# Moving the gating of the scan output by silu(z) from the Vector engine to a Scalar copy plus a Pool multiply

A Trainium2 kernel in raw Bass, reviewed for correctness before it was run.

## The reference

~~~python
import numpy as np
import jax
import jax.numpy as jnp
def _softmax(x, axis=-1):
    return jax.nn.softmax(x, axis=axis)
def _gelu(x):
    return jax.nn.gelu(x, approximate=True)
def _silu(x):
    return jax.nn.silu(x)
def _sigmoid(x):
    return jax.nn.sigmoid(x)
def _layernorm(x, axis=-1, eps=1e-05):
    m = jnp.mean(x, axis=axis, keepdims=True)
    v = jnp.var(x, axis=axis, keepdims=True)
    return (x - m) / jnp.sqrt(v + eps)
def _scatter_add(tgt, idx, src, axis=0):
    return tgt.at[idx].add(src)
def _segment_sum(src, seg, n):
    return jax.ops.segment_sum(src, seg, n)
kernel_name = 'mk_metaformer_d1_conv_nchw1024_r2_1088f7'
def setup_inputs(seed: int=0):
    np.random.seed(seed)
    _w = jnp.asarray
    def _rec_inputs():
        import jax
        import jax.numpy as jnp
        _gk = jax.random.key(seed)
        x = -0.0006537 + 1.001 * jax.random.normal(jax.random.fold_in(_gk, 1), (4, 512, 24, 24), jnp.float32)
        return x
    x = _rec_inputs()
    def _L0_conv_setup():
        import jax, jax.numpy as jnp
        import numpy as np
        DIM = 512
        R = 2
        D_MODEL = DIM // (R * R)
        D_INNER = 2 * D_MODEL
        D_STATE = 16
        D_CONV = 4
        DT_RANK = (D_MODEL + 15) // 16
        NUM_TOKENS = 1
        def pixel_shuffle(x, r):
            B, C, H, W = x.shape
            c = C // (r * r)
            x = x.reshape(B, c, r, r, H, W)
            x = x.transpose(0, 1, 4, 2, 5, 3)
            return x.reshape(B, c, H * r, W * r)
        def pixel_unshuffle(x, r):
            B, C, Hr, Wr = x.shape
            H, W = (Hr // r, Wr // r)
            x = x.reshape(B, C, H, r, W, r)
            x = x.transpose(0, 1, 3, 5, 2, 4)
            return x.reshape(B, C * r * r, H, W)
        def mamba_block(seq, in_proj_w, conv_w, conv_b, x_proj_w, dt_proj_w, dt_proj_b, A_log, D, out_proj_w):
            B, L, _ = seq.shape
            xz = jnp.einsum('bld,ed->ble', seq, in_proj_w)
            u, z = jnp.split(xz, 2, axis=-1)
            up = jnp.pad(u, ((0, 0), (D_CONV - 1, 0), (0, 0)))
            u = sum((up[:, k:k + L, :] * conv_w[:, k] for k in range(D_CONV))) + conv_b
            u = jax.nn.silu(u)
            x_dbl = jnp.einsum('bld,ed->ble', u, x_proj_w)
            dt, Bm, Cm = jnp.split(x_dbl, [DT_RANK, DT_RANK + D_STATE], axis=-1)
            dt = jax.nn.softplus(jnp.einsum('blr,dr->bld', dt, dt_proj_w) + dt_proj_b)
            A = -jnp.exp(A_log)
            def step(h, inputs):
                dt_t, B_t, C_t, u_t = inputs
                dA = jnp.exp(dt_t[:, :, None] * A)
                h = dA * h + (dt_t * u_t)[:, :, None] * B_t[:, None, :]
                y = jnp.einsum('bdn,bn->bd', h, C_t)
                return (h, y)
            h0 = jnp.zeros((B, D_INNER, D_STATE), dtype=seq.dtype)
            xs = (dt.transpose(1, 0, 2), Bm.transpose(1, 0, 2), Cm.transpose(1, 0, 2), u.transpose(1, 0, 2))
            _, ys = jax.lax.scan(step, h0, xs)
            y = ys.transpose(1, 0, 2) + u * D
            y = y * jax.nn.silu(z)
            return jnp.einsum('bld,ed->ble', y, out_proj_w)
        key = jax.random.key(seed)
        ks = jax.random.split(key, 12)
        s = lambda k, shape, scale=0.02: jax.random.normal(k, shape, dtype=jnp.float32) * scale
        inp = {'x': jax.random.normal(ks[0], (4, DIM, 24, 24), dtype=jnp.float32), 'global_token': jnp.zeros((1, NUM_TOKENS, D_MODEL), dtype=jnp.float32), 'in_proj_w': s(ks[1], (2 * D_INNER, D_MODEL)), 'conv_w': s(ks[2], (D_INNER, D_CONV), 0.1), 'conv_b': jnp.zeros((D_INNER,), dtype=jnp.float32), 'x_proj_w': s(ks[3], (DT_RANK + 2 * D_STATE, D_INNER)), 'dt_proj_w': s(ks[4], (D_INNER, DT_RANK), 0.1), 'dt_proj_b': jax.random.uniform(ks[5], (D_INNER,), dtype=jnp.float32, minval=-4.0, maxval=-2.0), 'A_log': jnp.log(jnp.broadcast_to(jnp.arange(1, D_STATE + 1, dtype=jnp.float32), (D_INNER, D_STATE))), 'D': jnp.ones((D_INNER,), dtype=jnp.float32), 'out_proj_w': s(ks[6], (D_MODEL, D_INNER))}
        return inp
    _L0_conv_all = _L0_conv_setup()
    _L0_conv_in = {k: v for k, v in _L0_conv_all.items() if k in ('global_token', 'in_proj_w', 'conv_w', 'conv_b', 'x_proj_w', 'dt_proj_w', 'dt_proj_b', 'A_log', 'D', 'out_proj_w')}
    del _L0_conv_all
    def _L0_ffn_setup():
        import jax, jax.numpy as jnp
        import numpy as np
        B, S, H = (2, 512, 512)
        E, K, I = (8, 2, 1024)
        NUM_SHARED = 1
        NORM_TOPK = True
        def _moe_forward(x, gate_w, w1, w2, w3, sw1, sw2, sw3):
            Bq, Sq, Hq = x.shape
            xf = x.reshape(-1, Hq)
            scores = jax.nn.softmax(xf @ gate_w.T, axis=-1)
            topk_w, topk_idx = jax.lax.top_k(scores, K)
            if NORM_TOPK:
                topk_w = topk_w / (jnp.sum(topk_w, axis=-1, keepdims=True) + 1e-20)
            combine = jnp.sum(jax.nn.one_hot(topk_idx, E, dtype=xf.dtype) * topk_w[..., None], axis=1)
            h1 = jnp.einsum('th,ehi->tei', xf, w1)
            h3 = jnp.einsum('th,ehi->tei', xf, w3)
            act = jax.nn.silu(h1) * h3
            y = jnp.einsum('tei,te,eih->th', act, combine, w2)
            s1 = jnp.einsum('th,nhi->tni', xf, sw1)
            s3 = jnp.einsum('th,nhi->tni', xf, sw3)
            shared = jnp.einsum('tni,nih->th', jax.nn.silu(s1) * s3, sw2) / NUM_SHARED
            return (y + shared).reshape(Bq, Sq, Hq)
        key = jax.random.key(seed)
        ks = jax.random.split(key, 8)
        s_h = 1.0 / np.sqrt(H)
        s_i = 1.0 / np.sqrt(I)
        return {'x': jax.random.normal(ks[0], (B, S, H), jnp.float32), 'gate_w': jax.random.normal(ks[1], (E, H), jnp.float32) * s_h, 'w1': jax.random.normal(ks[2], (E, H, I), jnp.float32) * s_h, 'w2': jax.random.normal(ks[3], (E, I, H), jnp.float32) * s_i, 'w3': jax.random.normal(ks[4], (E, H, I), jnp.float32) * s_h, 'sw1': jax.random.normal(ks[5], (NUM_SHARED, H, I), jnp.float32) * s_h, 'sw2': jax.random.normal(ks[6], (NUM_SHARED, I, H), jnp.float32) * s_i, 'sw3': jax.random.normal(ks[7], (NUM_SHARED, H, I), jnp.float32) * s_h}
    _L0_ffn_all = _L0_ffn_setup()
    _L0_ffn_in = {k: v for k, v in _L0_ffn_all.items() if k in ('gate_w', 'w1', 'w2', 'w3', 'sw1', 'sw2', 'sw3')}
    del _L0_ffn_all
    return {'x': x, 'L0_conv_global_token': _L0_conv_in['global_token'], 'L0_conv_in_proj_w': _L0_conv_in['in_proj_w'], 'L0_conv_conv_w': _L0_conv_in['conv_w'], 'L0_conv_conv_b': _L0_conv_in['conv_b'], 'L0_conv_x_proj_w': _L0_conv_in['x_proj_w'], 'L0_conv_dt_proj_w': _L0_conv_in['dt_proj_w'], 'L0_conv_dt_proj_b': _L0_conv_in['dt_proj_b'], 'L0_conv_A_log': _L0_conv_in['A_log'], 'L0_conv_D': _L0_conv_in['D'], 'L0_conv_out_proj_w': _L0_conv_in['out_proj_w'], 'L0_ffn_gate_w': _L0_ffn_in['gate_w'], 'L0_ffn_w1': _L0_ffn_in['w1'], 'L0_ffn_w2': _L0_ffn_in['w2'], 'L0_ffn_w3': _L0_ffn_in['w3'], 'L0_ffn_sw1': _L0_ffn_in['sw1'], 'L0_ffn_sw2': _L0_ffn_in['sw2'], 'L0_ffn_sw3': _L0_ffn_in['sw3']}
def reference(x, L0_conv_global_token, L0_conv_in_proj_w, L0_conv_conv_w, L0_conv_conv_b, L0_conv_x_proj_w, L0_conv_dt_proj_w, L0_conv_dt_proj_b, L0_conv_A_log, L0_conv_D, L0_conv_out_proj_w, L0_ffn_gate_w, L0_ffn_w1, L0_ffn_w2, L0_ffn_w3, L0_ffn_sw1, L0_ffn_sw2, L0_ffn_sw3):
    import jax
    import jax.numpy as jnp
    def _L0_conv_ref(x, global_token, in_proj_w, conv_w, conv_b, x_proj_w, dt_proj_w, dt_proj_b, A_log, D, out_proj_w):
        import jax, jax.numpy as jnp
        import numpy as np
        DIM = 512
        R = 2
        D_MODEL = DIM // (R * R)
        D_INNER = 2 * D_MODEL
        D_STATE = 16
        D_CONV = 4
        DT_RANK = (D_MODEL + 15) // 16
        NUM_TOKENS = 1
        def pixel_shuffle(x, r):
            B, C, H, W = x.shape
            c = C // (r * r)
            x = x.reshape(B, c, r, r, H, W)
            x = x.transpose(0, 1, 4, 2, 5, 3)
            return x.reshape(B, c, H * r, W * r)
        def pixel_unshuffle(x, r):
            B, C, Hr, Wr = x.shape
            H, W = (Hr // r, Wr // r)
            x = x.reshape(B, C, H, r, W, r)
            x = x.transpose(0, 1, 3, 5, 2, 4)
            return x.reshape(B, C * r * r, H, W)
        def mamba_block(seq, in_proj_w, conv_w, conv_b, x_proj_w, dt_proj_w, dt_proj_b, A_log, D, out_proj_w):
            B, L, _ = seq.shape
            xz = jnp.einsum('bld,ed->ble', seq, in_proj_w)
            u, z = jnp.split(xz, 2, axis=-1)
            up = jnp.pad(u, ((0, 0), (D_CONV - 1, 0), (0, 0)))
            u = sum((up[:, k:k + L, :] * conv_w[:, k] for k in range(D_CONV))) + conv_b
            u = jax.nn.silu(u)
            x_dbl = jnp.einsum('bld,ed->ble', u, x_proj_w)
            dt, Bm, Cm = jnp.split(x_dbl, [DT_RANK, DT_RANK + D_STATE], axis=-1)
            dt = jax.nn.softplus(jnp.einsum('blr,dr->bld', dt, dt_proj_w) + dt_proj_b)
            A = -jnp.exp(A_log)
            def step(h, inputs):
                dt_t, B_t, C_t, u_t = inputs
                dA = jnp.exp(dt_t[:, :, None] * A)
                h = dA * h + (dt_t * u_t)[:, :, None] * B_t[:, None, :]
                y = jnp.einsum('bdn,bn->bd', h, C_t)
                return (h, y)
            h0 = jnp.zeros((B, D_INNER, D_STATE), dtype=seq.dtype)
            xs = (dt.transpose(1, 0, 2), Bm.transpose(1, 0, 2), Cm.transpose(1, 0, 2), u.transpose(1, 0, 2))
            _, ys = jax.lax.scan(step, h0, xs)
            y = ys.transpose(1, 0, 2) + u * D
            y = y * jax.nn.silu(z)
            return jnp.einsum('bld,ed->ble', y, out_proj_w)
        B, C, H, W = x.shape
        xs = pixel_shuffle(x, R)
        seq = xs.reshape(B, D_MODEL, -1).transpose(0, 2, 1)
        tok = jnp.broadcast_to(global_token, (B, NUM_TOKENS, D_MODEL))
        seq = jnp.concatenate([tok, seq], axis=1)
        seq = mamba_block(seq, in_proj_w, conv_w, conv_b, x_proj_w, dt_proj_w, dt_proj_b, A_log, D, out_proj_w)
        seq = seq[:, -H * W * R * R:, :]
        out = seq.reshape(B, H * R, W * R, D_MODEL).transpose(0, 3, 1, 2)
        return pixel_unshuffle(out, R)
    def _L0_ffn_ref(x, gate_w, w1, w2, w3, sw1, sw2, sw3):
        import jax, jax.numpy as jnp
        import numpy as np
        B, S, H = (2, 512, 512)
        E, K, I = (8, 2, 1024)
        NUM_SHARED = 1
        NORM_TOPK = True
        def _moe_forward(x, gate_w, w1, w2, w3, sw1, sw2, sw3):
            Bq, Sq, Hq = x.shape
            xf = x.reshape(-1, Hq)
            scores = jax.nn.softmax(xf @ gate_w.T, axis=-1)
            topk_w, topk_idx = jax.lax.top_k(scores, K)
            if NORM_TOPK:
                topk_w = topk_w / (jnp.sum(topk_w, axis=-1, keepdims=True) + 1e-20)
            combine = jnp.sum(jax.nn.one_hot(topk_idx, E, dtype=xf.dtype) * topk_w[..., None], axis=1)
            h1 = jnp.einsum('th,ehi->tei', xf, w1)
            h3 = jnp.einsum('th,ehi->tei', xf, w3)
            act = jax.nn.silu(h1) * h3
            y = jnp.einsum('tei,te,eih->th', act, combine, w2)
            s1 = jnp.einsum('th,nhi->tni', xf, sw1)
            s3 = jnp.einsum('th,nhi->tni', xf, sw3)
            shared = jnp.einsum('tni,nih->th', jax.nn.silu(s1) * s3, sw2) / NUM_SHARED
            return (y + shared).reshape(Bq, Sq, Hq)
        return _moe_forward(x, gate_w, w1, w2, w3, sw1, sw2, sw3)
    def _gn(v, G=32, eps=1e-05):
        B_, C_, H_, W_ = v.shape
        g = v.reshape(B_, G, C_ // G, H_, W_)
        m = jnp.mean(g, axis=(2, 3, 4), keepdims=True)
        s = jnp.var(g, axis=(2, 3, 4), keepdims=True)
        return ((g - m) / jnp.sqrt(s + eps)).reshape(v.shape)
    def _ln_c(v, eps=1e-06):
        m = jnp.mean(v, axis=1, keepdims=True)
        s = jnp.var(v, axis=1, keepdims=True)
        return (v - m) / jnp.sqrt(s + eps)
    def _ln_t(v, eps=1e-05):
        m = jnp.mean(v, axis=-1, keepdims=True)
        s = jnp.var(v, axis=-1, keepdims=True)
        return (v - m) / jnp.sqrt(s + eps)
    def _to_tokens(v):
        B_, C_, H_, W_ = v.shape
        return v.reshape(B_, C_, H_ * W_).transpose(0, 2, 1)
    def _from_tokens(t, like):
        B_, C_, H_, W_ = like.shape
        return t.transpose(0, 2, 1).reshape(B_, C_, H_, W_)
    x = x + _L0_conv_ref(_ln_c(x), L0_conv_global_token, L0_conv_in_proj_w, L0_conv_conv_w, L0_conv_conv_b, L0_conv_x_proj_w, L0_conv_dt_proj_w, L0_conv_dt_proj_b, L0_conv_A_log, L0_conv_D, L0_conv_out_proj_w)
    t = _to_tokens(x)
    t = t + _L0_ffn_ref(_ln_t(t), L0_ffn_gate_w, L0_ffn_w1, L0_ffn_w2, L0_ffn_w3, L0_ffn_sw1, L0_ffn_sw2, L0_ffn_sw3)
    x = _from_tokens(t, x)
    return x
_drawn_inputs = setup_inputs
def setup_inputs(seed=0):
    import zlib
    import numpy as np
    out = dict(_drawn_inputs(seed))
    spreads = {'L0_conv_global_token': (0.0, 2.0),
     'L0_conv_conv_b': (0.0, 0.696),
     'L0_conv_D': (1.0, 0.6)}
    factors = {'L0_conv_in_proj_w': 6.539,
     'L0_conv_conv_w': 8.0,
     'L0_conv_x_proj_w': 8.0,
     'L0_conv_dt_proj_w': 8.0,
     'L0_conv_dt_proj_b': 8.0,
     'L0_conv_A_log': 8.0,
     'L0_conv_out_proj_w': 5.062,
     'L0_ffn_gate_w': 8.0,
     'L0_ffn_w1': 8.0,
     'L0_ffn_w2': 8.0,
     'L0_ffn_w3': 8.0,
     'L0_ffn_sw1': 8.0,
     'L0_ffn_sw2': 8.0,
     'L0_ffn_sw3': 8.0}
    for name, (base, spread) in spreads.items():
        noise = np.random.default_rng([zlib.crc32(name.encode()), seed]).standard_normal(out[name].shape)
        drawn = base * np.exp(spread * noise) if base else spread * noise
        out[name] = jnp.asarray(drawn.astype(out[name].dtype))
    for name, factor in factors.items():
        out[name] = (out[name] * factor).astype(out[name].dtype)
    return out
~~~

## The kernel before

This version passed the check below.

Parts that the change does not touch are left out, as marked.

~~~python
import concourse.bass as bass
from concourse import mybir
from contextlib import ExitStack
def kernel_body(nc, x, token, in_w, conv_w, conv_b, xp_w, dtp_w, dtp_b,
                                     A_log, D_skip, out_w, gate_w, w1, w2, w3, sw1, sw2, sw3, out):
    fp32, bf16, i32 = mybir.dt.float32, mybir.dt.bfloat16, mybir.dt.int32
    ALU, ACT, AX = mybir.AluOpType, mybir.ActivationFunctionType, mybir.AxisListType
    ds = bass.ds
    P = 128
    B, C, H, W = x.shape
    R = 2
    RR = R * R
    PIX = H * W
    HALF = in_w.shape[0] // 2 // P
    NS = A_log.shape[1]
    RANK = dtp_w.shape[1]
    TAPS = conv_w.shape[1]
    HIST = TAPS - 1
    JC = 6
    HC = H // JC
    CP = HC * W
    T = CP * RR
    NCH = B * JC
    BC = 2 * NS
    E = gate_w.shape[0]
    I = w1.shape[2]
    IK = I // P
    TOK = B * PIX
    RTT = (2 * TOK + E * (P - 1)) // P
    GC = 3
    GT = GC * CP
    NG = NCH // GC
    PH = 8
    WRING = 3
    BATCH = 3
    LGRP = NG - 2
    SETW = 3 * I * RR
    EPS_C, EPS_T = 1e-6, 1e-5
    AHEAD = 6
    HRING = 6
    RING = 4
    NPAIR = NS // 2
    RK = 3 * BC
    NQ = 4
    DS = P // NQ
    NJ = HALF * P // DS
    NPH = NS // 2
    SETUP = 8
    TOKEN_DONE = SETUP + 20
    R_CHOSEN = 33
    xrows = nc.dram_tensor("xrows", (TOK + P, C), fp32, kind="Internal").ap()
    crows = nc.dram_tensor("crows", (2, NS, T), fp32, kind="Internal").ap()
    dtd = nc.dram_tensor("dtd", (2, 2, HALF * P, T), fp32, kind="Internal").ap()
    yrows = nc.dram_tensor("yrows", (TOK + P, C), fp32, kind="Internal").ap()
    wsd = nc.dram_tensor("wsd", (3 * PH, P, RR * P), fp32, kind="Internal").ap()
    ctx = ExitStack()
    with ctx:
        def sb(name, shape, dt=fp32):
            return ctx.enter_context(nc.sbuf_tensor(name, shape, dt))
        def sem(name):
            return ctx.enter_context(nc.semaphore(name))
        X = sb("X", [P, B * RR, PIX])
        WALL = sb("WALL", [P, 2 * SETW])
# ... lines 64 to 100 left out
        XA = sb("XA", [P, 2 * RR * GT + PH * GT])
        XN = [XA[:, k * RR * GT:(k + 1) * RR * GT].rearrange("p (r q) -> p r q", r=RR) for k in range(2)]
# ... lines 103 to 110 left out
        z = [zz[:, k * HALF * T:(k + 1) * HALF * T].rearrange("p (h t) -> p h t", h=HALF) for k in range(2)]
        yd = sb("yd", [P, HALF, T])
        seq = [sb(f"seq{k}", [P, HIST + T]) for k in range(2)]
        S = [sb(f"S{k}", [3 * BC, T], bf16) for k in range(2)]
# ... lines 115 to 152 left out
        pair = [ctx.enter_context(nc.psum_tensor(f"pair{k}", [P, 2, 512], fp32)) for k in range(3)]
        single = [ctx.enter_context(nc.psum_tensor(f"single{k}", [P, 512], fp32)) for k in range(2)]
        bank = [pair[k // 2][:, k % 2, :] for k in range(6)] + [single[k][:, :] for k in range(2)]
        Yt, Dt = bank[0], pair[2]
        Bb = [bank[2], bank[3]]
        M0, M1, M2 = bank[6], bank[7], bank[1]
        STAT = T
        E1 = M2[:, CP:CP + GT]
        EE = [E1, bank[3][:, CP:CP + GT]]
# ... lines 162 to 185 left out
        f_u, f_zc = sem("f_u_silu"), sem("f_z_copied")
        f_z = sem("f_z_silu")
        f_bcps, f_dtps = sem("f_bc_in_psum"), sem("f_dt_in_psum")
        f_hi, f_res, f_mid, f_lo = (sem("f_bc_" + n) for n in "hi residue mid lo".split())
# ... lines 190 to 196 left out
        m_B = sem("m_B_in_psum")
        m_dA = sem("m_dA")
        m_C = [sem("m_C_loaded" + str(r)) for r in range(2)]
        m_dts, m_dtus = sem("m_dt_stored"), sem("m_dtu_stored")
        m_dtR = [sem("m_dt_spread" + str(h)) for h in range(HALF)]
        m_dtuR = [sem("m_dtu_spread" + str(h)) for h in range(HALF)]
        f_cr, f_cst = sem("f_c_rows_copied"), sem("f_c_rows_stored")
        m_dBu0, m_dBu = sem("m_dBu_half0"), sem("m_dBu")
        m_h0, m_h = sem("m_h_half0_scanned"), sem("m_h_scanned")
        m_hC, m_carry = sem("m_hC"), sem("m_carry_pair_copied")
        m_du = sem("m_D_u_added")
        m_y = sem("m_y_added")
        b_yd, b_ops, b_x = (sem("b_" + n) for n in "gated out_in_psum residual".split())
        b_mean, b_cen, b_sq, b_var, b_ln, b_rsq = (sem("b_" + n) for n in
                                                   "mean centred squared var ln rsqrt".split())
        b_st = sem("b_variance_copied")
        b_y2 = sem("b_rsqrt_squared")
        b_nw = sem("b_newton_step")
        b_xn = sem("b_normalised")
        b_tr, b_rows, b_lps, b_log = (sem("b_" + n) for n in
                                      "transposed rows_copied logits_in_psum logits".split())
        b_out = [sem("b_rows_stored0"), sem("b_rows_stored1")]
        r_ch = sem("routing_step")
        r_exp = sem("r_exp")
        r_ps = sem("r_counts_in_psum")
# ... lines 222 to 253 left out
        HOT_AT = ((1536, 2944), (0, 3072))
# ... lines 255 to 258 left out
        NLOAD = [0]
        NCONST = 9
# ... lines 261 to 282 left out
        PIECE_AT = ((-4, -2, 0, 2, 4, 6, 8, 10), (-2, 0, 2, 4, 6, 8, 10, 12), (-2, -1, 2, 3, 6, 7, 9, 10))
        FETCH_AT = ((0, 0, 1, 2, 3, 4, 6, 7), (0, 1, 2, 3, 4, 5, 7, 8), (0, 0, 2, 3, 4, 5, 6, 7))
        H1_OUT = (3, 5, 7, 9, 11, 13, 15, 17)
        GATED_AT = (0, 2, 4, 6, 8, 10, 12, 14)
        Y_OUT = (1, 5, 9, 12)
# ... lines 288 to 295 left out
        def _(sp):
# ... lines 297 to 342 left out
            def load_batch(n):
                first = BATCH * n % (3 * PH)
                sp.dma_start(wr2[:, n % 4, :, :, :].rearrange("p n k m -> p n (k m)"),
                             wsd[first:first + BATCH].rearrange("s p m -> p s m")).then_inc(e_w2[n % 4], 16)
            def store_c(g, k, loads):
                after(sp, m_C[k], 16 * NQ * loads)
# ... lines 349 to 371 left out
            def spread_dt(g, k, h):
                sp.wait_ge(m_dts, 16 * (HALF * g + h + 1))
                sp.sem_inc(s_sp_passed, 1)
                after(sp, m_dA, NS * (g - 1) + (h + 1) * NPH)
                spread_rows(dtR, k, 0, h, m_dtR[h])
            def spread_dtu(g, k, h):
                sp.wait_ge(m_dtus, 16 * (HALF * g + h + 1))
                sp.sem_inc(s_sp_passed, 1)
                after(sp, m_dBu, NS * (g - 1) + (h + 1) * NPH)
                spread_rows(dtuR, k, 1, h, m_dtuR[h])
            def store_rows(g, k):
# ... lines 383 to 389 left out
            for h in range(HALF):
                store_dtu(0, 0, h)
                spread_dtu(0, 0, h)
            def batch(b, first, last):
                for j in range(JC):
                    g, k = b * JC + j, j % 2
                    front = not (last and j == JC - 1)
                    def weights(at):
                        for q in range(PH):
                            if FETCH_AT[j % GC][q] == at and not first and not (last and j == JC - 1 and q + WRING >= PH):
                                next_piece(b, j, q)
                    if front:
# ... lines 402 to 406 left out
                    weights(2)
                    if not (first and j < 3):
                        store_rows(g - 3, 1 - k)
                    weights(3)
# ... lines 411 to 421 left out
                    if front:
                        spread_dt(g + 1, 1 - k, 1)
                        store_dtu(g + 1, 1 - k, 1)
                    if first and j < 4:
                        pieces_of_shared(j)
                    if first and 0 < j < 5:
                        zero_rows(5 * (j - 1), min(5 * j, TOK // P + 1))
                    if first and j == 4:
                        sp.wait_ge(s_wsd, 16 * (2 * PH + 1))
                        for n in range(WRING):
# ... lines 432 to 444 left out
            sp.wait_ge(m_carry, NPAIR * NCH - HRING // 2)
            sp.wait_ge(m_y, NPH * NCH)
            first_set = list(weights_of(1, WS1))
            for n in range(4, 2 * PH):
# ... lines 449 to 481 left out
        def _(pool):
# ... lines 483 to 553 left out
                pool.wait_ge(f_nw, 3 * g + 3)
                after(pool, f_zps, 2 * (g - 1))
                pool.wait_ge(f_cen, g + 1)
                sview = seq[k][:, HIST:].rearrange("p (h a w e) -> p a e h w", h=HC, a=R, w=W)
                cview = cen.rearrange("p (a e) (h w) -> p a e h w", a=R, h=HC)
                rview = st[:, 3, :].rearrange("p (h w) -> p h w", h=HC).unsqueeze(1).to_broadcast([P, R, HC, W])
                for a in range(R):
                    done = pool.tensor_tensor(sview[:, a], cview[:, a], rview, ALU.mult)
                done.then_inc(f_seq, 1)
            def low_part(g, k):
                pool.wait_ge(f_mid, g + 1)
                pool.tensor_tensor(S[k][0:BC, :], Rm[0:BC, :], S[k][0:BC, :], ALU.subtract).then_inc(f_lo, 1)
            def normalise(g, j):
                pool.wait_ge(b_nw, 3 * g + 3)
                pool.tensor_tensor(xn(j), xn(j), st2[:, 3, :].unsqueeze(1).to_broadcast([P, RR, CP]),
                                   ALU.mult).then_inc(b_xn, 1)
            def centre(b, j, mean, mc_sem, copied, done, dst, free, count):
                pool.wait_ge(mc_sem, copied)
                after(pool, free, count)
                on_a_count()
                pool.tensor_tensor(dst, xchunk(b, j), mean[:, :].unsqueeze(1).to_broadcast([P, RR, CP]),
                                   ALU.subtract).then_inc(done, 1)
            def front_centre(g, b, j):
                centre(b, j, mcp, f_mc, g - 1, f_cen, cen, f_seq, g)
            def back_centre(g, b, j):
# ... lines 579 to 588 left out
            sequence(1, 1)
            low_part(0, 0)
            front_centre(2, 0, 2)
            for n in range(NS):
                softplus_tail(n, 0, 0)
            def batch(b, first, last):
                for j in range(JC):
                    g, k = b * JC + j, j % 2
                    front = not (last and j == JC - 1)
                    front1 = not (last and j >= JC - 2)
                    front0 = not (last and j >= JC - 3)
                    late = not (first and j < 2)
                    lb, lj = (b if j >= 2 else b - 1), (j - 2) % JC
                    for n in range(NS):
                        i = NS * g + n
                        m = n % RING
                        pool.wait_ge(m_h, i + 1)
                        if n == 0:
                            pool.wait_ge(m_C[k], 16 * NQ * (b * (JC // 2) + j // 2 + 1))
                        after(pool, m_y, NPH * g + (n - RING) // 2 + 1)
                        pool.tensor_tensor(hC[m], hs[:, (NS * j + n) % HRING, :, :],
                                           Cs[k][:, n % NPH // 2, :].unsqueeze(1).to_broadcast([P, HALF, T]),
                                           ALU.mult).then_inc(m_hC, 1)
                        if front1 and n == 1:
                            newton(g + 2, st, f_st, f_y2, f_nw)
                        if front1 and n == 2:
                            history(g + 2, k, j == JC - 2)
                            sequence(g + 2, k)
                        if front and n == 9:
                            low_part(g + 1, 1 - k)
                        if front:
                            softplus_tail(n, g + 1, 1 - k)
                        if late and n == 6:
                            back_centre(g - 2, lb, lj)
                        if front0 and n == 10:
                            front_centre(g + 3, b if j < JC - 3 else b + 1, (j + 3) % JC)
                        if late and n == 14:
                            newton(g - 2, st2, b_st, b_y2, b_nw)
                        if late and n == 15:
                            normalise(g - 2, lj)
            batches(pool, batch)
            pool.wait_ge(m_h, NS * NCH)
            back_centre(NCH - 2, B - 1, JC - 2)
            newton(NCH - 2, st2, b_st, b_y2, b_nw)
            normalise(NCH - 2, JC - 2)
            back_centre(NCH - 1, B - 1, JC - 1)
            newton(NCH - 1, st2, b_st, b_y2, b_nw)
            normalise(NCH - 1, JC - 1)
            pool.wait_ge(r_idx, 1)
            pool.wait_ge(s_zero, 16 * 5)
            pool.wait_ge(m_du, HALF * NCH)
            pool.wait_ge(b_out[0], 16 * (NCH // 2))
            pool.wait_ge(b_out[1], 16 * (NCH // 2))
            def gather(t, k):
# ... lines 643 to 672 left out
        def _(sc):
# ... lines 674 to 686 left out
            def z_copy(g, r, h):
                sc.wait_ge(f_zps, 2 * g + h + 1)
                if h == 0:
                    after(sc, b_yd, 2 * (g - 1))
                nsc.activation(z[r][:, h, :], M1[:, 0:T], ACT.Copy).then_inc(f_zc, 1)
            def silu_z(g, r):
                sc.wait_ge(f_zc, 2 * g + 2)
                nsc.activation(z[r][:, :, :], z[r][:, :, :], ACT.Silu).then_inc(f_z, 1)
            def bc_hi(g, k):
                sc.wait_ge(f_bcps, g + 1)
                after(sc, m_B, NPH * (g - 1))
                after(sc, f_dtps, 2 * g)
                nsc.activation(dtr[:, :], M0[RK:RK + RANK, 0:T], ACT.Copy).then_inc(f_rank, 1)
                nsc.activation(S[k][:, :], M0[0:3 * BC, 0:T], ACT.Copy).then_inc(f_hi, 1)
                after(sc, f_cst, 16 * g)
                nsc.activation(bcrow[:, :], M0[0:BC, 0:T], ACT.Copy).then_inc(f_cr, 1)
            def bc_mid(g, k):
                sc.wait_ge(f_res, g + 1)
                nsc.activation(S[k][0:2 * BC, :], Rm[:, :], ACT.Copy).then_inc(f_mid, 1)
            def abs_relu(g, h):
                if h == 1:
# ... lines 708 to 712 left out
            def exps(g):
# ... lines 714 to 721 left out
                sc.wait_ge(f_one, g + 1)
                nsc.activation(onex[:, :, :], onex[:, :, :], ACT.Copy, bias=-1.0).then_inc(f_e1, 1)
                exp_and_ln()
            def square(g, cen_done, sq_done, src, dst, var_done):
# ... lines 726 to 739 left out
                rsqrt(g, st2, b_st, b_ln, b_rsq, b_y2, b_xn, g)
            def mean_copy(g, dst, ps, mean_sem, mc_sem, cen_sem):
                sc.wait_ge(mean_sem, g + 1)
                after(sc, cen_sem, g)
                nsc.activation(dst[:, :], ps, ACT.Copy).then_inc(mc_sem, 1)
            def out_copy(g, b, j):
                sc.wait_ge(b_ops, g + 1)
                ov = M0[:, 0:T].rearrange("p (h a w e) -> p a e h w", h=HC, a=R, w=W)
                for a in range(R):
                    xv = X[:, ds(b * RR + a * R, R), j * CP:(j + 1) * CP].rearrange("p e (h w) -> p e h w", h=HC)
                    done = nsc.activation(xv, ov[:, a], ACT.Copy)
                done.then_inc(b_x, 1)
            def rows_copy(g, k, ps):
                sc.wait_ge(b_tr, g + 1)
                after(sc, b_out[1 - k], (g + k) * 8)
                nsc.activation(rows[:, :], ps[0:CP, :], ACT.Copy).then_inc(b_rows, 1)
            def logits(g, ps):
                sc.wait_ge(b_lps, g + 1)
                dst = Lg[:, g, :] if isinstance(g, int) else Lg[:, ds(g, 1), :].rearrange("p a e -> p (a e)")
                nsc.activation(dst, ps[0:CP, 0:E], ACT.Copy).then_inc(b_log, 1)
            def h1_copy(G, q, ps):
                sc.wait_ge(e_ps, 3 * PH * G + q + 1)
                nsc.activation(act8[:, q, :], ps, ACT.Copy).then_inc(e_h1, 1)
            def shared_silu(G):
                sc.wait_ge(e_h1, PH * (G + 1))
                nsc.activation(act8[:, :, :], act8[:, :, :], ACT.Silu).then_inc(e_sil, 1)
            def y_to_x(G, b, half, r, ps):
                sc.wait_ge(e_ps, 3 * PH * G + 2 * PH + 2 * r + 2)
                nsc.activation(xgroup(b, half, r), ps, ACT.Copy).then_inc(e_y, 1)
            def carry_pair(g, j, q):
                i = NS * g + 2 * q
                s = (NS * j + 2 * q) % HRING
                sc.wait_ge(m_h, i + 2)
                nsc.activation(carry[:, 2 * q:2 * q + 2, :], hs[:, s:s + 2, :, T - 1], ACT.Copy).then_inc(m_carry, 1)
            sc.wait_ge(s_setup, SETUP + 1)
            for h in range(HALF):
                nsc.activation(u[1][:, h, 0:1], M0[:, h:h + 1], ACT.Silu, bias=cb[:, h:h + 1])\
                   .then_inc(s_setup, 1)
            sc.wait_ge(s_setup, SETUP + 4)
            nsc.activation(S[1][:, 0:1], M0[0:3 * BC, 4:5], ACT.Copy)
            nsc.activation(dtr[:, 0:1], M0[RK:RK + RANK, 4:5], ACT.Copy).then_inc(s_setup, 1)
            sc.wait_ge(s_setup, SETUP + 6)
            nsc.activation(S[1][0:2 * BC, 0:1], Rm[:, 0:1], ACT.Copy).then_inc(s_setup, 1)
            sc.wait_ge(s_setup, SETUP + 9)
            for h in range(HALF):
# ... lines 785 to 807 left out
            def batch(b, first, last):
                for j in range(JC):
# ... lines 810 to 812 left out
                    front0 = not (last and j >= JC - 3)
                    late = not (first and j < 2)
                    behind = not (first and j == 0)
                    late3 = not (first and j < 3)
                    bb, bj = (b if j else b - 1), (j - 1) % JC
                    lj = (j - 2) % JC
                    for n in range(NS):
                        i = NS * g + n
                        h, q, c = n // NPH, n % NPH // 2, 2 * (n % 2)
                        if q == 0 and c == 0:
                            sc.wait_ge(m_dtR[h], 16 * NQ * (g + 1))
# ... lines 824 to 828 left out
                        if n % 2 == 0:
                            if n >= HRING:
                                carry_pair(g, j, (n - HRING) // 2)
                            elif not (first and j == 0):
                                carry_pair(g - 1, (j - 1) % JC, (n + NS - HRING) // 2)
                        if front1 and n == 1:
                            square(g + 2, f_cen, f_sq, cen, sq, f_var)
                        if not first:
                            G, phase = group_of(b, j), j % GC
                            for q in range(PH):
                                if phase == H1_OUT[q] // NS and n == H1_OUT[q] % NS:
                                    h1_copy(G, q, E1)
                        if n == 2:
                            if front:
                                silu_u(g + 1, 1 - k)
                            silu_z(g, k)
                            if not first and j % GC == 1:
                                shared_silu(group_of(b, j))
                            exp_and_ln()
                        if front and n == 4:
                            bc_hi(g + 1, 1 - k)
                        if front and n == 5:
                            abs_relu(g + 1, 1)
                        if front1 and n == 6:
                            front_rsqrt(g + 2)
                        if late3 and n == 7:
                            rows_copy(g - 3, 1 - k, M1)
                        if front and n == 7:
                            abs_relu(g + 1, 0)
                            exps(g + 1)
                        if front and n == 8:
                            bc_mid(g + 1, 1 - k)
                        if front and n == 12:
                            z_copy(g + 1, (j + 1) % 2, 0)
                        if front and n == 14:
                            z_copy(g + 1, (j + 1) % 2, 1)
                        if n == 10:
                            if late:
# ... lines 867 to 870 left out
                                mean_copy(g - 2, mcp2, M1[:, STAT:STAT + CP], b_mean, b_mc, b_cen)
                        if late and n == 14:
                            square(g - 2, b_cen, b_sq, xn(lj), sq2, b_var)
                        if n == 11:
                            if behind:
                                out_copy(g - 1, bb, bj)
                            if front0:
                                mean_copy(g + 3, mcp, M0[:, STAT:STAT + CP], f_mean, f_mc, f_cen)
                        if late3 and n == 3:
                            back_rsqrt(g - 3)
            batches(sc, batch)
            L0, L1 = LGRP, LGRP + 1
            back_rsqrt(NCH - 3)
            sc.wait_ge(b_mean, NCH - 1)
            logits(NCH - 3, bank[5])
            mean_copy(NCH - 2, mcp2, bank[5][:, STAT:STAT + CP], b_mean, b_mc, b_cen)
            h1_copy(L0, 0, EE[0])
            out_copy(NCH - 1, B - 1, JC - 1)
            square(NCH - 2, b_cen, b_sq, xn(JC - 2), sq2, b_var)
            h1_copy(L0, 1, EE[1])
            mean_copy(NCH - 1, mcp2, M0[:, STAT:STAT + CP], b_mean, b_mc, b_cen)
            back_rsqrt(NCH - 2)
            rows_copy(NCH - 3, 1, bank[4])
            h1_copy(L0, 2, EE[0])
            square(NCH - 1, b_cen, b_sq, xn(JC - 1), sq2, b_var)
# ... lines 896 to 915 left out
            def xT_copy(t, k):
                sc.wait_ge(t_xps, t + 1)
                nsc.activation(xT[k].rearrange("p r t -> p (r t)"), bank[4][:, :], ACT.Copy).then_inc(t_xT, 1)
            def silu(t, q):
                sc.wait_ge(t_h, 2 * t + q + 1)
# ... lines 921 to 923 left out
            def y_copy(t, k):
                sc.wait_ge(t_yps, t + 2)
                if not (isinstance(t, int) and t < 2):
                    sc.wait_ge(t_add[k], (t - k) * 8)
                nsc.activation(yout[k], bank[7][:, :], ACT.Copy).then_inc(t_y, 1)
            def tile(t, k, behind=True, ahead=True):
                silu(t, 0)
                silu(t, 1)
                if ahead:
                    xT_copy(t + 1, 1 - k)
                if behind:
                    y_copy(t - 1, 1 - k)
            sc.wait_ge(b_yd, 2 * NCH)
            sc.wait_ge(m_dtus, 16 * HALF * NCH)
            xT_copy(0, 0)
            tile(0, 0, behind=False)
            tile(1, 1)
            tile(2, 0)
# ... lines 942 to 948 left out
        def _(v):
# ... lines 950 to 1000 left out
            def centre(g, b, j, mean_sem, done, dst, ps, free, count):
                v.wait_ge(mean_sem, g + 1)
                after(v, free, count)
                nv.tensor_tensor(dst, xchunk(b, j), ps.unsqueeze(1).to_broadcast([P, RR, CP]),
                                 ALU.subtract).then_inc(done, 1)
            def residue(g, k):
                v.wait_ge(f_hi, g + 1)
                v.wait_ge(f_cr, g + 1)
                v.wait_ge(f_rank, g + 1)
                after(v, f_mid, g)
                after(v, f_lo, g)
                nv.tensor_tensor(Rm[:, :], M0[0:2 * BC, 0:T], S[k][0:2 * BC, :], ALU.subtract).then_inc(f_res, 1)
            def gate_y(g, r, h):
                v.wait_ge(m_y, NPH * g + (h + 1) * (NPH // 2))
                v.wait_ge(f_z, g + 1)
                after(v, b_ops, g)
                nv.tensor_tensor(yd[:, h, :], Yt[:, 0:T], z[r][:, h, :], ALU.mult).then_inc(b_yd, 1)
            def shared_gate(G, q, ps):
                v.wait_ge(e_sil, G + 1)
                v.wait_ge(e_ps, 3 * PH * G + PH + q + 1)
                nv.tensor_tensor(act8[:, q, :], act8[:, q, :], ps, ALU.mult).then_inc(e_act, 1)
            v.wait_ge(s_setup, TOKEN_DONE)
            v.wait_ge(s_x0, 16)
            for g in range(2):
                centre(g, 0, g, f_mean, f_cen, cen, bank[g][:, 0:CP], f_seq, g)
                front_variance(g, bank[2 + g][:, 0:CP])
            v.wait_ge(s_w2, 16)
            for r in range(RR):
                last = nv.tensor_copy(w2p[:, r * IK * P:(r + 1) * IK * P].rearrange("p (k m) -> p k m", k=IK),
# ... lines 1030 to 1033 left out
            def batch(b, first, last):
                for j in range(JC):
# ... lines 1036 to 1038 left out
                    front0 = not (last and j >= JC - 3)
                    late = not (first and j < 2)
                    behind = not (first and j == 0)
                    bb, bj = (b if j else b - 1), (j - 1) % JC
                    for n in range(NS):
                        i = NS * g + n
                        m = (NS * j + n) % HRING
                        h, ph, c = n // NPH, n // 2, 2 * (n % 2)
                        Bq = Bb[ph % 2]
                        stat = Bq[:, STAT:STAT + CP]
                        if n % 2 == 0:
                            v.wait_ge(m_B, NPH * g + ph + 1)
                        if front1 and n == 0:
                            front_variance(g + 2, stat)
                        if late and n == 14:
                            back_variance(g - 2, stat)
                        if n % NPH == 0:
                            v.wait_ge(m_dtuR[h], 16 * NQ * (g + 1))
                        dBu = (Dt[:, 0, 0:T], Dt[:, 1, 0:T])
                        after(v, m_h0, i)
                        nv.tensor_tensor(dBu[0], dtuR[:, h * NQ + c, :], Bq[:, 0:T], ALU.mult).then_inc(m_dBu0, 1)
                        after(v, m_h, i)
                        nv.tensor_tensor(dBu[1], dtuR[:, h * NQ + c + 1, :], Bq[:, 0:T], ALU.mult).then_inc(m_dBu, 1)
                        if front and n == 1:
                            residue(g + 1, 1 - k)
                        if behind and n == 3:
                            gate_y(g - 1, 1 - k, 1)
                        if n == 11:
                            gate_y(g, k, 0)
                        if not first and j % GC == 1 and n in GATED_AT:
                            shared_gate(group_of(b, j), GATED_AT.index(n), E1)
                        if not first and j % GC == 2 and n in Y_OUT:
                            r = Y_OUT.index(n)
                            v.wait_ge(e_ps, 3 * PH * group_of(b, j) + 2 * PH + 2 * r + 2)
                            xv = xgroup(b - 1, j // GC, r)
                            nv.tensor_tensor(xv, xv, E1, ALU.add).then_inc(e_y, 1)
                        v.wait_ge(m_dA, i + 1)
                        after(v, m_hC, i - HRING + 1)
                        after(v, m_carry, NPAIR * g + (n - HRING) // 2 + 1)
                        for e in range(2):
                            init = (h0 if j == 0 else carry)[:, n, e:e + 1]
                            v.wait_ge((m_dBu0, m_dBu)[e], i + 1)
                            scan = nv.tensor_tensor_scan(hs[:, m, e, :], dA[(NS * j + n) % AHEAD][:, e, :],
                                                         dBu[e], init, ALU.mult, ALU.add)
                            scan.then_inc((m_h0, m_h)[e], 1)
            batches(v, batch)
            gate_y(NCH - 1, 1, 1)
            back_variance(NCH - 2, M1[:, 0:CP])
            back_variance(NCH - 1, bank[2][:, 0:CP])
            step = [0]
            def link(ins):
                step[0] += 1
                ins.then_inc(r_ch, 1)
                v.wait_ge(r_ch, step[0])
            Lv = Lg[:, :, :]
            ge, eg = "p (g e) -> p g e", "p (e g) -> p e g"
            q0, q1, q2, q3, q4, q5 = rt
            def g3(t):
                return t.rearrange(ge, e=E)
# ... lines 1098 to 1244 left out
        def _(pe):
# ... lines 1246 to 1328 left out
            def out_product(g, b, j):
                pe.wait_ge(b_yd, 2 * (g + 1))
                after(pe, b_x, g)
                ov = M0[:, 0:T].rearrange("p (h a w e) -> p a h w e", h=HC, a=R, w=W)
                for h in range(HALF):
                    mm(M0[:, 0:T], Wo[:, h, :], yd[:, h, :], start=(h == 0), stop=False)
                for a in range(R):
                    xv = X[:, ds(b * RR + a * R, R), j * CP:(j + 1) * CP].rearrange("p e (h w) -> p h w e", h=HC)
                    last = mm(ov[:, a], ident[:, :], xv, start=False, stop=(a == R - 1))
                last.then_inc(b_ops, 1)
            def row_transposes(g, j, ps):
                pe.wait_ge(b_xn, g + 1)
# ... lines 1341 to 1427 left out
            dt_product(0, 0)
            z_first(0, 0)
            z_second(0, 0)
            for two in range(2):
                u_first(1, 1, two)
            for two in range(2):
                u_second(1, 1, two)
            def spread(g, j, p):
                mm(Bb[p % 2][:, 0:T], sel[:, p % NQ, :], S[j % 2][:, :], start=True, stop=True).then_inc(m_B, 1)
            def add_pair(g, k, n):
                h, q = n // NPH, n % NPH // 2
                if q == 0:
                    after(pe, b_yd, HALF * g + h)
                    mm(Yt[:, 0:T], Dg[:, h, :], u[k][:, h, :], start=True, stop=False).then_inc(m_du, 1)
                pe.wait_ge(m_hC, NS * g + n + 1)
                for c in range(NQ):
                    last = mm(Yt[c * DS:(c + 1) * DS, 0:T], fold[:, :], hC[(n - 1 + c // 2) % RING][:, c % 2, :],
                              start=False, stop=(q == NQ - 1), tile_position=(0, c * DS))
                last.then_inc(m_y, 1)
            pe.wait_ge(f_st, 2)
            pe.wait_ge(f_sq, 3)
            mean_of(sq, f_var, Bb[0][:, STAT:STAT + CP])
            pe.wait_ge(s_x, 16 * (B - 1))
            pe.wait_ge(f_lo, 1)
            for p in range(2):
                spread(0, 0, p)
            projections(1, 1)
            def batch(b, first, last):
                for j in range(JC):
                    g, k = b * JC + j, j % 2
                    front = not (last and j == JC - 1)
                    front1 = not (last and j >= JC - 2)
                    front0 = not (last and j >= JC - 3)
                    late = not (first and j < 2)
                    behind = not (first and j == 0)
                    late3 = not (first and j < 3)
                    lb, lj = (b if j >= 2 else b - 1), (j - 2) % JC
                    bb, bj = (b if j else b - 1), (j - 1) % JC
                    for n in range(NS):
# ... lines 1467 to 1472 left out
                        if n % 2 == 1:
                            if ph < NPH - 2:
                                spread(g, j, ph + 2)
                            elif front:
                                if ph == NPH - 2:
                                    pe.wait_ge(f_lo, g + 2)
                                spread(g + 1, j + 1, ph + 2 - NPH)
                            if n >= 3:
                                add_pair(g, k, n - 2)
                            elif behind:
                                add_pair(g - 1, 1 - k, NS - 1)
                        if front0 and n == 13:
# ... lines 1485 to 1510 left out
                        if n == 4 and front0:
                            pe.wait_ge(f_abs, 2 * g + 4)
                            mean_of(xchunk(b if j < JC - 3 else b + 1, (j + 3) % JC), f_mean, M0[:, STAT:STAT + CP])
                        if n == 5 and behind:
                            after(pe, f_abs, 2 * g + 4 if front else 2 * NCH)
                            out_product(g - 1, bb, bj)
# ... lines 1517 to 1522 left out
                        for q in range(PH):
                            if not first and PIECE_AT[j % GC][q] == n:
                                piece(group_of(b, j), b - 1, j // GC, j % GC, q)
                        for q in range(PH):
                            if PIECE_AT[(j + 1) % GC][q] == n - NS:
                                if j == JC - 1 and not last:
                                    piece(group_of(b + 1, 0), b, 0, 0, q)
                                elif j < JC - 1 and not first:
                                    piece(group_of(b, j + 1), b - 1, (j + 1) // GC, (j + 1) % GC, q)
            batches(pe, batch)
# ... lines 1533 to 1600 left out
            def act_transpose(t):
                for q in range(2):
# ... lines 1603 to 1608 left out
                    last.then_inc(t_aps, 1)
            def tile(t, k, behind=True, ahead=True):
                up(t, k)
                if ahead:
                    x_transpose(t + 1, 1 - k)
                if behind:
                    down(t - 1)
                act_transpose(t)
# ... lines 1617 to 1641 left out
            pe.wait_ge(r_done, 1)
            tile(0, 0, behind=False)
            tile(1, 1)
            tile(2, 0)
# ... lines 1646 to 1661 left out
_INS = ['x', 'L0_conv_global_token', 'L0_conv_in_proj_w', 'L0_conv_conv_w', 'L0_conv_conv_b', 'L0_conv_x_proj_w',
        'L0_conv_dt_proj_w', 'L0_conv_dt_proj_b', 'L0_conv_A_log', 'L0_conv_D', 'L0_conv_out_proj_w',
        'L0_ffn_gate_w', 'L0_ffn_w1', 'L0_ffn_w2', 'L0_ffn_w3', 'L0_ffn_sw1', 'L0_ffn_sw2', 'L0_ffn_sw3']
def kernel(**inputs):
# ... lines 1666 to 1671 left out
    for name in _INS:
        a = _np.ascontiguousarray(inputs[name])
        arrays[f"in_{name}_dram"] = a
        args.append(nc.dram_tensor(f"in_{name}_dram", a.shape, _mybir.dt.from_np(a.dtype), kind="ExternalInput").ap())
    shape = inputs['x'].shape
    args.append(nc.dram_tensor("out_0_dram", shape, _mybir.dt.float32, kind="ExternalOutput").ap())
# ... lines 1678 to 1681 left out
~~~

## The change

The gate `y * silu(z)` was one Vector instruction per half chunk that read the accumulator `Yt` from PSUM. Since Pool cannot read PSUM, the Scalar engine now copies each half of `Yt` into `yd` (`y_half_copy`, counted by the new semaphore `b_yc`), and Pool multiplies `yd` by `z` in place (`gate_y`, still counted by `b_yd`). TensorE may restart `Yt` as soon as the copy is done, so `add_pair` waits on `b_yc`. The aim is to take two instructions per chunk off the Vector engine, which carries the scans.

~~~diff
--- before.py
+++ after.py
@@ -205,8 +205,9 @@
         m_h0, m_h = sem("m_h_half0_scanned"), sem("m_h_scanned")
         m_hC, m_carry = sem("m_hC"), sem("m_carry_pair_copied")
         m_du = sem("m_D_u_added")
         m_y = sem("m_y_added")
+        b_yc = sem("b_y_copied")
         b_yd, b_ops, b_x = (sem("b_" + n) for n in "gated out_in_psum residual".split())
         b_mean, b_cen, b_sq, b_var, b_ln, b_rsq = (sem("b_" + n) for n in
                                                    "mean centred squared var ln rsqrt".split())
         b_st = sem("b_variance_copied")
@@ -562,8 +563,12 @@
                 done.then_inc(f_seq, 1)
             def low_part(g, k):
                 pool.wait_ge(f_mid, g + 1)
                 pool.tensor_tensor(S[k][0:BC, :], Rm[0:BC, :], S[k][0:BC, :], ALU.subtract).then_inc(f_lo, 1)
+            def gate_y(g, k, h):
+                pool.wait_ge(b_yc, HALF * g + h + 1)
+                pool.wait_ge(f_z, g + 1)
+                pool.tensor_tensor(yd[:, h, :], yd[:, h, :], z[k][:, h, :], ALU.mult).then_inc(b_yd, 1)
             def normalise(g, j):
                 pool.wait_ge(b_nw, 3 * g + 3)
                 pool.tensor_tensor(xn(j), xn(j), st2[:, 3, :].unsqueeze(1).to_broadcast([P, RR, CP]),
                                    ALU.mult).then_inc(b_xn, 1)
@@ -597,8 +602,9 @@
                     front = not (last and j == JC - 1)
                     front1 = not (last and j >= JC - 2)
                     front0 = not (last and j >= JC - 3)
                     late = not (first and j < 2)
+                    behind = not (first and j == 0)
                     lb, lj = (b if j >= 2 else b - 1), (j - 2) % JC
                     for n in range(NS):
                         i = NS * g + n
                         m = n % RING
@@ -615,8 +621,12 @@
                             history(g + 2, k, j == JC - 2)
                             sequence(g + 2, k)
                         if front and n == 9:
                             low_part(g + 1, 1 - k)
+                        if n == 11:
+                            gate_y(g, k, 0)
+                        if behind and n == 3:
+                            gate_y(g - 1, 1 - k, 1)
                         if front:
                             softplus_tail(n, g + 1, 1 - k)
                         if late and n == 6:
                             back_centre(g - 2, lb, lj)
@@ -626,8 +636,9 @@
                             newton(g - 2, st2, b_st, b_y2, b_nw)
                         if late and n == 15:
                             normalise(g - 2, lj)
             batches(pool, batch)
+            gate_y(NCH - 1, 1, 1)
             pool.wait_ge(m_h, NS * NCH)
             back_centre(NCH - 2, B - 1, JC - 2)
             newton(NCH - 2, st2, b_st, b_y2, b_nw)
             normalise(NCH - 2, JC - 2)
@@ -748,8 +759,12 @@
                 for a in range(R):
                     xv = X[:, ds(b * RR + a * R, R), j * CP:(j + 1) * CP].rearrange("p e (h w) -> p e h w", h=HC)
                     done = nsc.activation(xv, ov[:, a], ACT.Copy)
                 done.then_inc(b_x, 1)
+            def y_half_copy(g, h):
+                sc.wait_ge(m_y, NPH * g + (h + 1) * (NPH // 2))
+                after(sc, b_ops, g)
+                nsc.activation(yd[:, h, :], Yt[:, 0:T], ACT.Copy).then_inc(b_yc, 1)
             def rows_copy(g, k, ps):
                 sc.wait_ge(b_tr, g + 1)
                 after(sc, b_out[1 - k], (g + k) * 8)
                 nsc.activation(rows[:, :], ps[0:CP, :], ACT.Copy).then_inc(b_rows, 1)
@@ -850,8 +865,12 @@
                         if front and n == 5:
                             abs_relu(g + 1, 1)
                         if front1 and n == 6:
                             front_rsqrt(g + 2)
+                        if behind and n == 7:
+                            y_half_copy(g - 1, 1)
+                        if n == 15:
+                            y_half_copy(g, 0)
                         if late3 and n == 7:
                             rows_copy(g - 3, 1 - k, M1)
                         if front and n == 7:
                             abs_relu(g + 1, 0)
@@ -879,8 +898,9 @@
                         if late3 and n == 3:
                             back_rsqrt(g - 3)
             batches(sc, batch)
             L0, L1 = LGRP, LGRP + 1
+            y_half_copy(NCH - 1, 1)
             back_rsqrt(NCH - 3)
             sc.wait_ge(b_mean, NCH - 1)
             logits(NCH - 3, bank[5])
             mean_copy(NCH - 2, mcp2, bank[5][:, STAT:STAT + CP], b_mean, b_mc, b_cen)
@@ -1009,13 +1029,8 @@
                 v.wait_ge(f_rank, g + 1)
                 after(v, f_mid, g)
                 after(v, f_lo, g)
                 nv.tensor_tensor(Rm[:, :], M0[0:2 * BC, 0:T], S[k][0:2 * BC, :], ALU.subtract).then_inc(f_res, 1)
-            def gate_y(g, r, h):
-                v.wait_ge(m_y, NPH * g + (h + 1) * (NPH // 2))
-                v.wait_ge(f_z, g + 1)
-                after(v, b_ops, g)
-                nv.tensor_tensor(yd[:, h, :], Yt[:, 0:T], z[r][:, h, :], ALU.mult).then_inc(b_yd, 1)
             def shared_gate(G, q, ps):
                 v.wait_ge(e_sil, G + 1)
                 v.wait_ge(e_ps, 3 * PH * G + PH + q + 1)
                 nv.tensor_tensor(act8[:, q, :], act8[:, q, :], ps, ALU.mult).then_inc(e_act, 1)
@@ -1060,12 +1075,8 @@
                         after(v, m_h, i)
                         nv.tensor_tensor(dBu[1], dtuR[:, h * NQ + c + 1, :], Bq[:, 0:T], ALU.mult).then_inc(m_dBu, 1)
                         if front and n == 1:
                             residue(g + 1, 1 - k)
-                        if behind and n == 3:
-                            gate_y(g - 1, 1 - k, 1)
-                        if n == 11:
-                            gate_y(g, k, 0)
                         if not first and j % GC == 1 and n in GATED_AT:
                             shared_gate(group_of(b, j), GATED_AT.index(n), E1)
                         if not first and j % GC == 2 and n in Y_OUT:
                             r = Y_OUT.index(n)
@@ -1081,9 +1092,8 @@
                             scan = nv.tensor_tensor_scan(hs[:, m, e, :], dA[(NS * j + n) % AHEAD][:, e, :],
                                                          dBu[e], init, ALU.mult, ALU.add)
                             scan.then_inc((m_h0, m_h)[e], 1)
             batches(v, batch)
-            gate_y(NCH - 1, 1, 1)
             back_variance(NCH - 2, M1[:, 0:CP])
             back_variance(NCH - 1, bank[2][:, 0:CP])
             step = [0]
             def link(ins):
@@ -1436,9 +1446,9 @@
                 mm(Bb[p % 2][:, 0:T], sel[:, p % NQ, :], S[j % 2][:, :], start=True, stop=True).then_inc(m_B, 1)
             def add_pair(g, k, n):
                 h, q = n // NPH, n % NPH // 2
                 if q == 0:
-                    after(pe, b_yd, HALF * g + h)
+                    after(pe, b_yc, HALF * g + h)
                     mm(Yt[:, 0:T], Dg[:, h, :], u[k][:, h, :], start=True, stop=False).then_inc(m_du, 1)
                 pe.wait_ge(m_hC, NS * g + n + 1)
                 for c in range(NQ):
                     last = mm(Yt[c * DS:(c + 1) * DS, 0:T], fold[:, :], hC[(n - 1 + c // 2) % RING][:, c % 2, :],
~~~

## The check

The check is the build for the chip, then a run in the instruction-level simulator with its race detector on. The run must end, and the outputs must be finite and agree with the reference within bounds. The ways it can end:

A. it passes
B. a data race: two accesses to the same memory (SBUF, PSUM or DRAM) that nothing orders, a PSUM bank conflict among them
C. a semaphore race: a wait that different increments can meet, or an increment or clear that is not ordered with a wait and can change what the wait sees
D. deadlock or hang: instructions wait on each other for ever, whether the build finds the cycle, the simulator stops, or the run times out
E. NaN or inf turns up in an output or on the way
F. wrong values: finite, but they differ from the reference by more than the check allows
G. a read of memory that was never written or still holds another tile's data, or an access out of bounds
H. the build refuses the kernel: no space, an operand or instruction that the hardware rules do not allow, or a check of the builder such as low-precision accumulation
I. the chip stops the program with an error

## The review, before the run

Sizes: NCH = 24, NS = 16, NPH = 8, HALF = 2.

**`Yt` (PSUM).** TensorE writes it in `add_pair`, and Scalar now reads it after `m_y` reaches 8g + 4(h+1). The next first pair waits `after(pe, b_yc, HALF * g + h)`. Copies run in the order (0,0), (0,1), (1,0), and so on, so 2g + h is exactly the previous copy. No bank conflict here.

**`yd`.**
- Scalar writes it after `after(sc, b_ops, g)`, so the previous chunk's `out_product` has read it.
- Pool multiplies after `b_yc` ≥ 2g + h + 1.
- TensorE reads after `b_yd` ≥ 2(g+1).

All three are ordered.

**`z`.** Pool waits `f_z` ≥ g + 1. `z_copy(g + 1)` waits `b_yd` ≥ 2g, so both gates of g − 1 are done before that slot is overwritten. The indices (k, 1 − k) are unchanged and JC is even. Safe.

**Vector.** It loses its waits on `m_y`, `f_z` and `b_ops`. In the visible code, `hs`, `carry`, `Rm` and `act8` have their own waits. Safe as far as shown.

**New waits inside the loop.**
- TensorE at n = 3 waits for Scalar's n = 7 copy. That copy follows `abs_relu(g + 1, 1)` at n = 5, which needs a dt product from TensorE. In phase 0 the piece at TensorE n = 2 reuses `E1`, so it must already follow Scalar's n = 7 `h1_copy`. The dt product therefore lies earlier.
- TensorE at n = 11 waits for Scalar's n = 15 copy, which follows `z_copy` at n = 12 and 14. The piece at TensorE n = 10 must likewise follow `h1_copy` at Scalar n = 15, so those z products are earlier too.
- Pool at n = 3 and n = 11 waits for Scalar n = 7 and n = 15. Those need scans only through n = 1 and n = 9. No cycle.

**Order of `back_rsqrt` and the second-half copy.** Pool at n = 14 of chunk g runs `newton(g - 2, st2, b_st, b_y2, b_nw)`, which refines that chunk's rsqrt. Scalar produces it by `back_rsqrt(g - 3)` at n == 3, that is, at n = 3 of the following chunk. Pool therefore stops between n = 14 and n = 15 until Scalar reaches that point. In the loop this is harmless, because `y_half_copy(g - 1, 1)` stands at n == 7, after n == 3.

**Tail: the place that deserves the least trust.** No following chunk exists, so the tail supplies `back_rsqrt(NCH - 3)`, formerly its first instruction group. The change puts `y_half_copy(NCH - 1, 1)` ahead of it, the reverse of the loop's order. With numbers:

1. Scalar waits `m_y` ≥ 8·23 + 8 = 192.
2. TensorE's `add_pair` at n = 13 of chunk 23 brings `m_y` to 191. The last pair, n = 15, needs `pe.wait_ge(m_hC, NS * g + n + 1)` = 384.
3. Pool has issued `hC` through n = 14, so `m_hC` = 383. It then enters `newton(21, ...)` before the `hC` of n = 15.
4. That Newton step needs the rsqrt of chunk 21. The loop's last `back_rsqrt` was for chunk 20, and chunk 21's stands behind Scalar's wait of step 1.

Scalar waits for TensorE, TensorE for Pool, and Pool for Scalar. Each queue is in order and nothing else raises these semaphores. The body of `newton` is not shown, but it cannot start without the rsqrt it refines. Pool's own tail `gate_y` is never reached.

**Numerics, shapes and space.** The product is the same in fp32. The Pool operands are all in SBUF, and one more semaphore is used. No concern.

Chances: A 4%, B 3%, C 1%, D 89%, E 0%, F 1%, G 1%, H 1%, I 0%.

Forecast: D

## The result

The version deadlocked.

~~~text
DeadlockException: Deadlock detected!
simulate(): machine quiescent with 22 timeline(s) still parked — deadlock:
  core 0 I-12068: parked on SemWait { wait: SyncWait { sync_type: semaphore, id: 184, ant_name: Some("b_var"), wait_mode: sem_ge_imm, wait_value: Some(23), wait_reg: None }, receive_overhead_ns: 11 }
  core 0 I-1446: parked on SemWait { wait: SyncWait { sync_type: semaphore, id: 176, ant_name: Some("m_y_added"), wait_mode: sem_ge_imm, wait_value: Some(192), wait_reg: None }, receive_overhead_ns: 0 }
  core 0 I-16163: parked on DeviceAcquire { device: Engine { engine: PE, component: WAIT_STAGE }, role: OTHER, parts: DeviceParts { mask: 65535, mode: 0 } }
  core 0 I-16163: parked on SemWait { wait: SyncWait { sync_type: semaphore, id: 173, ant_name: Some("m_hC"), wait_mode: sem_ge_imm, wait_value: Some(384), wait_reg: None }, receive_overhead_ns: 29 }
  core 0 I-16164: parked on DeviceAcquire { device: Engine { engine: PE, component: WAIT_STAGE }, role: OTHER, parts: DeviceParts { mask: 65535, mode: 0 } }
  core 0 I-16165: parked on DeviceAcquire { device: Engine { engine: PE, component: WAIT_STAGE }, role: OTHER, parts: DeviceParts { mask: 65535, mode: 0 } }
  core 0 I-16166: parked on DeviceAcquire { device: Engine { engine: PE, component: WAIT_STAGE }, role: OTHER, parts: DeviceParts { mask: 65535, mode: 0 } }
  core 0 I-16169: parked on DeviceAcquire { device: Engine { engine: PE, component: WAIT_STAGE }, role: OTHER, parts: DeviceParts { mask: 65535, mode: 0 } }
  core 0 I-4150: parked on SemWait { wait: SyncWait { sync_type: semaphore, id: 188, ant_name: Some("b_rsqrt_squared"), wait_mode: sem_ge_imm, wait_value: Some(22), wait_reg: None }, receive_overhead_ns: 35 }
  core 0 I-4152: parked on DeviceAcquire { device: Engine { engine: Pool, component: WAIT_STAGE }, role: OTHER, parts: DeviceParts { mask: 65535, mode: 0 } }
  core 0 I-7543: parked on SemWait { wait: SyncWait { sync_type: semaphore, id: 176, ant_name: Some("m_y_added"), wait_mode: sem_ge_imm, wait_value: Some(192), wait_reg: None }, receive_overhead_ns: 4 }
  Core 0: PE waits for PL, PL waits for ACT, ACT waits for PE.
  The program has branches, so an instruction said to be still to come may never run.
  Core 0: PE is stuck at I-16163 (Matmult, kernel.py:1454): m_hC (Sem173) is 383 and must be >= 384. PL I-4158 (TensorTensor, kernel.py:615) would add 1, but comes 5 instructions after I-4150, where PL is stuck.
[cut]
~~~

## The repair

A later version passed the same check. Against the failing version:

~~~diff
--- before.py
+++ after.py
@@ -893,20 +893,20 @@
                         if n == 11:
                             if behind:
                                 out_copy(g - 1, bb, bj)
                             if front0:
                                 mean_copy(g + 3, mcp, M0[:, STAT:STAT + CP], f_mean, f_mc, f_cen)
                         if late3 and n == 3:
                             back_rsqrt(g - 3)
             batches(sc, batch)
             L0, L1 = LGRP, LGRP + 1
+            back_rsqrt(NCH - 3)
             y_half_copy(NCH - 1, 1)
-            back_rsqrt(NCH - 3)
             sc.wait_ge(b_mean, NCH - 1)
             logits(NCH - 3, bank[5])
             mean_copy(NCH - 2, mcp2, bank[5][:, STAT:STAT + CP], b_mean, b_mc, b_cen)
             h1_copy(L0, 0, EE[0])
             out_copy(NCH - 1, B - 1, JC - 1)
             square(NCH - 2, b_cen, b_sq, xn(JC - 2), sq2, b_var)
             h1_copy(L0, 1, EE[1])
             mean_copy(NCH - 1, mcp2, M0[:, STAT:STAT + CP], b_mean, b_mc, b_cen)
             back_rsqrt(NCH - 2)
~~~

## Why

The fault is the order of two lines in the Scalar engine's tail: `y_half_copy(NCH - 1, 1)` stands before `back_rsqrt(NCH - 3)`. The Scalar engine's queue runs in order, so the copy's wait holds back the rsqrt.

With NCH = 24, NS = 16 and NPH = 8, three engines meet in the last chunk, g = 23.

**Pool.** At n = 14 it issues the `hC` multiply, which brings `m_hC` to 16·23 + 15 = 383. It then enters `newton(g - 2, st2, b_st, b_y2, b_nw)`, that is, chunk 21. The `hC` multiply of n = 15 comes later in code order. The message shows I-4150 waiting for `b_rsqrt_squared` ≥ 22, which is 21 + 1. It also says that I-4158, which would add the missing count to `m_hC`, comes 5 instructions after it.

**Scalar.** `back_rsqrt` passes `b_y2` into `rsqrt`, so it supplies that semaphore. Inside the loop, `back_rsqrt(g - 3)` at n == 3 of chunk 23 covers chunk 20. Chunk 21 is left to the tail, behind the new copy. That copy waits for `m_y` ≥ 8·23 + 2·4 = 192.

**TensorE.** `add_pair` for n = 13 of chunk 23 brings `m_y` to 191. The last pair, n = 15, stands after it and first waits for `m_hC` ≥ 16·23 + 15 + 1 = 384. The message shows the Matmult I-16163 parked there with `m_hC` at 383.

So TensorE waits for Pool, Pool for Scalar and Scalar for TensorE, the same ring the message gives: "PE waits for PL, PL waits for ACT, ACT waits for PE." The Vector engine is only a victim. The wait for `b_var` ≥ 23 fits `back_variance(NCH - 2, ...)`, which depends on Scalar's later `square(NCH - 2, ...)`.

In the loop the same pair of calls is harmless. `back_rsqrt` comes at n == 3 and the second-half copy at n == 7, so Pool is released before Scalar waits for the last `m_y` of the previous chunk. The tail reversed that order. In the version before, nothing in Scalar's tail stood ahead of `back_rsqrt(NCH - 3)`. The final gate was on Vector, where it delayed nothing that Pool needed before its `hC` multiply of n = 15.

The repair is only the swap. `back_rsqrt(NCH - 3)` now precedes the copy and raises `b_y2`. Pool then finishes `newton` and issues the last `hC`, TensorE finishes the last pair, and `m_y` reaches 192, which releases Scalar's copy. This removes an edge from the ring, so it is a cure and does not merely silence the check. The rest of the original change (`b_yc`, Pool's `gate_y`, the in-loop copies, the new wait in `add_pair`) is unchanged in the version that passes, so none of it had to change.

Two things stay open. Two entries wait for `m_y` ≥ 192, I-1446 and I-7543. The printed code has two such waits, in `y_half_copy(NCH - 1, 1)` and in `sp.wait_ge(m_y, NPH * NCH)`, and the part of the message shown does not say which is which. The body of `rsqrt` and the line that opens `back_rsqrt` are left out, so the raising of `b_y2` there is read from the arguments of the printed `rsqrt` call, the semaphore's name and the message's "PL waits for ACT".

## On a chip

The chip would hang as well. The PSUM page states that the ScalarE, VectorE and GpSimdE queues are strictly first-in first-out and that matmuls keep program order, so none of the instructions that the ring needs could pass the wait in front of it, and the page on debugging hangs lists unsatisfiable semaphore waits as a cause of kernel hangs. This was not run on a chip.

## The review in hindsight

The forecast was right, and the cause it named is the one the tool reported. The deciding step was comparing the tail with the loop: "The change puts `y_half_copy(NCH - 1, 1)` ahead of it, the reverse of the loop's order."

The review then worked out `m_y` at 191 of 192, `m_hC` at 383 of 384 and the rsqrt of chunk 21. The message confirms 383 against 384, the wait for 192, and `b_rsqrt_squared` ≥ 22.

Its check of the in-loop waits inferred the place of hidden products from the reuse of `E1`. The run supports that result, since TensorE, Scalar, Vector and Pool all got at least as far as n = 14 of the last chunk, and so does the later passing version, which keeps those in-loop lines.

## What to carry to other kernels

When work moves to another engine, treat each new wait as a barrier for everything behind it in that engine's in-order queue. List what the later instructions supply and to whom. Check the tail separately: a loop can order two calls safely by their trip numbers, while hand-written calls after the loop may reverse them. Follow the last counts with real numbers, here 383 of 384 and 192, and check for each wait that its supplier does not stand behind a wait that depends on it.
